# A change to a kernel

A Trainium2 kernel in raw Bass. Each change is traced through the code before it is run; then its result is given, and at the end why.

## The inputs

From the reference program:

~~~python
kernel_name = 'mk_sandwich_d2_jaxref_r8_c09c84'
~~~

The reference program's inputs, by name, type and shape:

~~~text
L0_attn_x: float32 [16, 512, 128]
L0_attn_w_qkv: float32 [3072, 128]
L0_attn_w_out: float32 [128, 1024]
L0_ffn_centroids: float32 [8, 128]
L0_ffn_ln_g: float32 [128]
L0_ffn_ln_b: float32 [128]
L0_ffn_w1: float32 [8, 128, 512]
L0_ffn_b1: float32 [8, 512]
L0_ffn_w2: float32 [8, 512, 128]
L0_ffn_b2: float32 [8, 128]
L1_attn_Wqkv: float32 [128, 384]
L1_attn_bqkv: float32 [384]
L1_attn_Wout: float32 [128, 128]
L1_attn_bout: float32 [128]
L1_ffn_W1: float32 [128, 512]
L1_ffn_b1: float32 [512]
L1_ffn_quantum_phases: float32 [512]
L1_ffn_quantum_weights_real: float32 [512]
L1_ffn_quantum_weights_imag: float32 [512]
L1_ffn_W2: float32 [512, 128]
L1_ffn_b2: float32 [128]
~~~

## The kernel

This version passes the check below. Parts that the changes do not touch are left out, as marked.

~~~python
from collections import namedtuple
from contextlib import ExitStack
import numpy as np
import concourse.bass as bass
from concourse import mybir
F32 = mybir.dt.float32
F32R = mybir.dt.float32r
BF16 = mybir.dt.bfloat16
I32 = mybir.dt.int32
ALU = mybir.AluOpType
ACT = mybir.ActivationFunctionType
AX_X = mybir.AxisListType.X
# ... lines 13 to 16 left out
def l0_attention(nc, x_in, w_l0, wo_l0, rope_l0, masks_q, masks_k, ident_in, x1, mean, comb1):
    NB, T, C = x_in.shape
    NT = T // 128
    HD = 64
    PAIRS = wo_l0.shape[1]
# ... lines 22 to 25 left out
    QD = 32
# ... lines 27 to 30 left out
    x_v = x_in.rearrange("b (t p) c -> b p t c", p=128)
    with ExitStack() as ctx:
        def sb(name, shape, dt=F32):
            return ctx.enter_context(nc.sbuf_tensor("a_" + name, shape, dt))
        def ps(name, shape):
            return ctx.enter_context(nc.psum_tensor("a_" + name, shape, F32))
        def sem(name):
            return ctx.enter_context(nc.semaphore("a_" + name))
# ... lines 39 to 44 left out
        ident = sb("ident", [128, 128])
        identb = sb("identb", [128, 128], BF16)
        ones = sb("ones", [128, QD])
        xpre = sb("xpre", [128, NT, C])
        xres = sb("xres", [128, NT, C])
        turn = sb("turn", [128, T])
# ... lines 51 to 71 left out
        comb = sb("comb", [128, NT])
# ... lines 73 to 83 left out
        loaded = sem("loaded")
# ... lines 85 to 124 left out
        NLOADS = 4
# ... lines 126 to 144 left out
        def use_of(b, k, s, what, left):
            u = uses.index((what, s))
            last = left + s <= PAIRS
# ... lines 148 to 155 left out
        def program(engine, step):
            many = 10 * PAIRS
# ... lines 158 to 170 left out
        def _(sp):
            sp.dma_start(xpre[:], x_v[0]).then_inc(xpre_in, 16)
            sp.dma_start(ident[:], ident_in).then_inc(ident_loaded, 16)
            sp.dma_start(w_whole, w_l0).then_inc(w_loaded, 16)
            sp.dma_start(rope[:], rope_l0).then_inc(loaded, 16)
            sp.dma_start(mq[:], masks_q).then_inc(loaded, 16)
            sp.dma_start(mk[:], masks_k).then_inc(loaded, 16)
            sp.dma_start(wo_sb[:], wo_l0).then_inc(loaded, 16)
            sp.wait_ge(proj_done, 1)
            sp.dma_start(xpre[:], x_v[1]).then_inc(xpre_in, 16)
            sp.dma_start(xres[:], x_v[0]).then_inc(xres_in, 16)
            def step(b, k, s, before, left):
# ... lines 183 to 189 left out
                if due(s, LOAD_X, before, left):
# ... lines 191 to 194 left out
                    sp.dma_start(xpre[:], x_v[e]).then_inc(xpre_in, 16)
                if due(s, LOAD_RES, before, left) and before >= LOAD_RES + PAIRS:
                    e = batch_of(b, s, LOAD_RES)
                    sp.wait_ge(x1_ready, e)
                    sp.dma_start(xres[:], x_v[e]).then_inc(xres_in, 16)
            program(sp, step)
        @block.gpsimd
        def _(pool):
            nc.gpsimd.memset(neg_half[:], -0.5).then_inc(const_set, 1)
            nc.gpsimd.memset(ones[:], 1.0).then_inc(const_set, 1)
            for k in range(2):
                nc.gpsimd.memset(kB[k][:, 0:WIN], 0.0).then_inc(const_set, 1)
            def factors(b):
                pool.wait_ge(stats1, b + 1)
                nc.gpsimd.tensor_tensor(comb[:], ve[:], neg_half[:], ALU.pow).then_inc(comb_ready, 1)
            def sum_factors(b):
                pool.wait_ge(sum_stats, b + 1)
                nc.gpsimd.tensor_tensor(comb1[:, bass.ds(NT * b, NT)], ve3[:], neg_half[:], ALU.pow).then_inc(sum_step, 1)
# ... lines 213 to 217 left out
            pool.wait_ge(loaded, 16 * NLOADS)
            def step(b, k, s, before, left):
                n = PAIRS * b + s
                if alive(0, before, left):
                    pool.wait_ge(swapped[s % 2], 64 * (PAIRS // 2 * b + s // 2 + 1))
                    for side in range(2):
                        nc.gpsimd.tensor_tensor(other[s % 2][:, side, :], other[s % 2][:, side, :], rope[:, 1, :],
                                                ALU.mult).then_inc(rope2_done, 1)
# ... lines 226 to 239 left out
        def _(act):
# ... lines 241 to 252 left out
            nc.scalar.copy(identb[:], ident[:]).then_inc(identb_ready, 1)
# ... lines 254 to 308 left out
        def _(dve):
            def statistics(b):
# ... lines 311 to 320 left out
                nc.vector.tensor_scalar(ve[:], mv1[:, :, 1], 1.0 + 1e-6, 1e-11, ALU.mult, ALU.add).then_inc(stats1, 1)
# ... lines 322 to 327 left out
            def turned_low(b, k):
                dve.wait_ge(xnT_hi_ready, b + 1)
                nc.vector.tensor_tensor(xnT_lo[k][:], turn[:], xnT_hi[k][:], ALU.subtract).then_inc(xnT_ready, 1)
# ... lines 331 to 334 left out
            nc.vector.tensor_tensor(w_lo[:], w_whole, w_hi[:], ALU.subtract).then_inc(w_ready, 1)
            dve.wait_ge(loaded, 16 * NLOADS)
# ... lines 337 to 348 left out
            def output(b):
# ... lines 350 to 356 left out
                nc.vector.tensor_tensor(x1[:, bass.ds(NT * b, NT), :], ysb[:], xres[:], ALU.add).then_inc(x1_ready, 1)
            def sum_statistics(b):
# ... lines 359 to 372 left out
                nc.vector.tensor_scalar(ve3[:], mv3[:, :, 1], 1.0 + 1e-5, 1e-10, ALU.mult, ALU.add).then_inc(sum_stats, 1)
            def step(b, k, s, before, left):
                n = PAIRS * b + s
                if alive(0, before, left):
                    if before >= 4:
                        dve.wait_ge(st_done, 2 * (n - 3))
                    for side, (what, dst) in enumerate((("q", qT[s % 4]), ("k", kT[s % 4]))):
                        use, bank, _ = use_of(b, k, s, what, left)
                        dve.wait_ge(copied, use + 1)
                        nc.vector.tensor_tensor(dst[:], proj[bank][:, 0:T], rope[:, 0, :], ALU.mult).then_inc(rope_done, 1)
                if due(s, LOW_X, before, left):
                    turned_low(batch_of(b, s, LOW_X), 1 - k)
                if s % 2 == 1 and alive(LAG_REST, before, left):
                    quad, _ = quad_of(b, s, LAG_REST)
                    dve.wait_ge(av_done, 2 * quad + 2)
                    nc.vector.tensor_tensor(oT[:, 2 * ((s - LAG_REST) // 2 % 2) + 1, :], o_ps[:, 0:T], rden[:],
                                            ALU.mult).then_inc(norm_done, 1)
# ... lines 390 to 414 left out
                if s % 2 == 0 and alive(LAG_HEAD, before, left):
# ... lines 416 to 418 left out
                    nc.vector.tensor_tensor(oT[:, 2 * ((s - LAG_HEAD) // 2 % 2), :], o_ps[:, 0:T], rden[:],
                                            ALU.mult).then_inc(norm_done, 1)
            program(dve, step)
        @block.tensor
        def _(pe):
# ... lines 424 to 461 left out
            pe.wait_ge(loaded, 16 * NLOADS)
# ... lines 463 to 520 left out
            def sums(k_p):
                for t in range(NT):
                    for i in range(4):
                        ins = nc.tensor.matmul(o_ps[QD * i:QD * (i + 1), 128 * t:128 * t + widths[t]], ones[:],
# ... lines 525 to 536 left out
            def step(b, k, s, before, left):
# ... lines 538 to 574 left out
                    pe.wait_ge(exp_done, 8 * quad + 8)
                    if before >= LAG_SUM + 2:
                        pe.wait_ge(norm_done, 2 * quad)
                    sums(chunk % 2)
                if s % 2 == 0 and alive(LAG_HEAD, before, left):
                    quad, chunk = quad_of(b, s, LAG_HEAD)
                    pe.wait_ge(rden_done, quad + 1)
                    if chunk == 0:
                        use, _, _ = use_of(b if s >= LAG_HEAD else b - 1, k, V_FIRST - 1, "v", left + s - V_FIRST + 1)
# ... lines 584 to 596 stand in the diff
        def ps(name, shape):
            return ctx.enter_context(nc.psum_tensor("b_" + name, shape, F32))
        def sem(name):
            return ctx.enter_context(nc.semaphore("b_" + name))
        cent = sb("cent", [128, E])
        gamma = sb("gamma", [128, 1])
        beta = sb("beta", [128, 1])
# ... lines 604 to 609 stand in the diff
        sign = sb("sign", [128, E, TILES], I32)
        key = sb("key", [128, E, TILES], I32)
        half_i = sb("half_i", [128, E, TILES], I32)
        half_j = sb("half_j", [128, E, TILES], I32)
        hi1 = sb("hi1", [128, E, TILES])
        lo1 = sb("lo1", [128, E, TILES])
        free = sb("free", [128, TILES])
        place = sb("place", [128, TILES])
        a1 = sb("a1", [128, TILES])
# ... lines 619 to 624 left out
        run = sb("run", [128, TILES])
# ... lines 626 to 629 left out
        first = sb("first", [128, TIES])
# ... lines 631 to 642 left out
        all_ps = ps("all", [128, 512])
        loaded = sem("loaded")
        zz_ready = sem("zz_ready")
        zz_turned = sem("zz_turned")
        nT_ready = sem("nT_ready")
        sc_done = sem("sc_done")
        sc_kept = sem("sc_kept")
        chain = sem("chain")
        cnt_ready = sem("cnt_ready")
# ... lines 652 to 660 stand in the diff
            for m in range(4):
                one(m, m % 2)
            with engine.Fori(2, GROUPS // 2) as i:
                for k in range(2):
                    one(2 * i + k, k)
        def at_least(m, n):
            return not isinstance(m, int) or m >= n
        block = ctx.enter_context(nc.Block())
        @block.sync
        def _(sp):
            sp.dma_start(cent[:], cent_t).then_inc(loaded, 16)
            sp.dma_start(gamma[:], ln_g).then_inc(loaded, 16)
            sp.dma_start(beta[:], ln_b).then_inc(loaded, 16)
# ... lines 674 to 686 stand in the diff
            def one(m, k):
                act.wait_ge(zz_turned, m + 1)
                if at_least(m, 2):
                    act.wait_ge(sc_done, m - 1)
                nc.scalar.activation(nT[k][:], tp[k][:], ACT.Identity, bias=beta[:], scale=gamma[:]).then_inc(nT_ready, 1)
            groups(act, one)
        @block.tensor
        def _(pe):
            pe.wait_ge(loaded, 16 * NLOADS)
            def scores(m, k):
# ... lines 697 to 699 left out
                for t in range(G4):
                    ins = nc.tensor.matmul(sp_ps[k][:, t * E:(t + 1) * E], nT[k][:, t * 128:(t + 1) * 128], cent[:],
                                           start=True, stop=True)
                ins.then_inc(sc_done, 1)
            def one(m, k):
                pe.wait_ge(zz_ready, m + 1)
                if at_least(m, 2):
                    pe.wait_ge(nT_ready, m - 1)
                for t in range(G4):
                    ins = nc.tensor.transpose(tp[k][:, t * 128:(t + 1) * 128], zz[k][:, t, :], ident[:])
                ins.then_inc(zz_turned, 1)
                if at_least(m, 1):
                    scores(m - 1, 1 - k)
            groups(pe, one)
            scores(GROUPS - 1, 1)
            def ranks(flags, n):
                pe.wait_ge(tied_ready, n)
                nc.tensor.matmul(pre_ps[:, 0:TILES], before[:], flags[:], start=True, stop=True)
                nc.tensor.matmul(all_ps[:, 0:TILES], ones[:], flags[:], start=True, stop=True).then_inc(rank_ready, 1)
            with pe.Fori(0, E - 1) as e:
                for n in range(CNT):
                    pe.wait_ge(cnt_ready, CNT * e + n + 1)
                    nc.tensor.matmul(tot[:, 0:TIES], ones[:], count[:], start=True, stop=True).then_inc(tot_ready, 1)
                ranks(tied, 2 * e + 1)
                ranks(taken, 2 * e + 2)
            ranks(taken, 2 * (E - 1) + 1)
        @block.vector
        def _(dve):
# ... lines 728 to 733 left out
            nc.vector.memset(free[:], 1.0)
            nc.vector.memset(place[:], 0.0)
# ... lines 736 to 741 left out
            for k in range(TIES):
                nc.vector.memset(first[:, k:k + 1], float((k + 1) * 4 ** (DIGITS - 1) + 1))
            def kept(m, k):
                dve.wait_ge(sc_done, m + 1)
                nc.vector.tensor_copy(score[:, :, bass.ds(m * G4, G4)],
                                      sp_ps[k][:, 0:G4 * E].rearrange("p (t e) -> p e t", e=E)).then_inc(sc_kept, 1)
            def one(m, k):
                if at_least(m, 2):
                    dve.wait_ge(zz_turned, m - 1)
                for u in range(G4):
                    t = m * G4 + u
                    ins = nc.vector.tensor_scalar(zz[k][:, u, :], x1[:, t, :], mean[:, bass.ds(t, 1)],
                                                  comb[:, bass.ds(t, 1)], ALU.subtract, ALU.mult)
                ins.then_inc(zz_ready, 1)
                if at_least(m, 2):
                    kept(m - 2, k)
# ... lines 758 to 769 left out
            def expert(e, last):
# ... lines 771 to 780 left out
                def search(values, needed, thr):
                    nc.vector.memset(thr[:], 1.0)
                    link(nc.vector.tensor_copy(tries[:], first[:]))
                    for d in reversed(range(DIGITS)):
# ... lines 785 to 794 left out
                        if d:
                            ins = nc.vector.scalar_tensor_tensor(tries[:], digit[:].to_broadcast([128, TIES]),
                                                                 float(4 ** d), tries_base[:], ALU.mult, ALU.add)
                            step[0] += 2
                            ins.then_inc(chain, 1)
                            nc.vector.scalar_tensor_tensor(thr[:], digit[:], float(4 ** d), thr[:],
                                                           ALU.mult, ALU.add).then_inc(chain, 1)
                            dve.wait_ge(chain, PER * e + done + step[0] - 1)
                        else:
                            link(nc.vector.scalar_tensor_tensor(thr[:], digit[:], 1.0, thr[:], ALU.mult, ALU.add))
                def ranked(flags_done, n):
                    flags_done.then_inc(tied_ready, 1)
                    dve.wait_ge(rank_ready, n)
                    link(nc.vector.tensor_tensor_scan(run[:], one_col[:], all_ps[:, 0:TILES], 0.0, ALU.mult, ALU.add))
                    link(nc.vector.tensor_tensor(run[:], run[:], all_ps[:, 0:TILES], ALU.subtract))
                    link(nc.vector.tensor_tensor(rank[:], run[:], pre_ps[:, 0:TILES], ALU.add))
                if last:
                    ins = nc.vector.tensor_copy(taken[:], free[:])
                    ranked(ins, 2 * e + 1)
                else:
                    link(nc.vector.tensor_tensor(a1[:], hi1[:, e, :], free[:], ALU.mult))
# ... lines 816 to 819 left out
                    link(nc.vector.tensor_tensor(need[1][:], need[0][:], tot[:, 0:1], ALU.subtract))
                    link(nc.vector.tensor_tensor(b1[:], eq[:], lo1[:, e, :], ALU.mult))
# ... lines 822 to 824 left out
                    nc.vector.tensor_tensor(need[2][:], need[1][:], tot[:, 0:1], ALU.subtract)
                    ins = nc.vector.tensor_scalar(tied[:], b1[:], thr[1][:], None, ALU.is_equal)
                    ranked(ins, 2 * e + 1)
                    link(nc.vector.scalar_tensor_tensor(eq[:], rank[:], need[2][:], tied[:], ALU.is_lt, ALU.mult))
                    link(nc.vector.tensor_tensor(above[:], above[:], above2[:], ALU.add))
                    link(nc.vector.tensor_tensor(eq[:], eq[:], above[:], ALU.add))
                    ins = nc.vector.tensor_copy(taken[:], eq[:])
                    ranked(ins, 2 * e + 2)
                link(nc.vector.scalar_tensor_tensor(run[:], rank[:], base[:], taken[:], ALU.add, ALU.mult))
                nc.vector.tensor_tensor(place[:], place[:], run[:], ALU.add)
                nc.vector.tensor_tensor(free[:], free[:], taken[:], ALU.subtract)
# ... lines 836 to 847 stand in the diff
    NF = F // 128
# ... lines 849 to 854 stand in the diff
        def sb(name, shape, dt=F32):
            return ctx.enter_context(nc.sbuf_tensor("c_" + name + "_", shape, dt))
        def ps(name, shape):
            return ctx.enter_context(nc.psum_tensor("c_" + name + "_", shape, F32))
        def sem(name):
            return ctx.enter_context(nc.semaphore("c_" + name))
        gamma = sb("gamma", [128, 1])
        beta = sb("beta", [128, 1])
        ident = sb("ident", [128, 128])
# ... lines 864 to 867 left out
        xs = [sb(f"xs_{k}", [128, NT, C]) for k in range(U)]
# ... lines 869 to 871 left out
        comb = [sb(f"comb_{k}", [128, NT]) for k in range(U)]
# ... lines 873 to 877 left out
        hT = [sb(f"hT_{k}", [128, CH]) for k in range(2)]
        gT = [sb(f"gT_{k}", [128, NF, CH]) for k in range(2)]
        yT = sb("yT", [128, CH])
# ... lines 881 to 887 left out
        in_ps = [ps(f"in_{k}", [128, CH]) for k in range(2)]
        h_ps = [ps(f"h_{k}", [128, CH]) for k in range(2)]
        y_ps = [ps(f"y_{k}", [128, CH]) for k in range(2)]
        back_ps = [ps(f"back_{k}", [128, CH]) for k in range(2)]
        loaded = sem("loaded")
        w_in = [sem(f"w_in{k}") for k in range(2)]
        xs_in = [sem(f"xs_in{k}") for k in range(U)]
# ... lines 895 to 912 left out
        def chunks(engine, one):
            for u in range(U):
                one(0, u, u == 0, False)
            with engine.Fori(1, TURNS - 1) as i:
                for u in range(U):
                    one(i, u, False, False)
            for u in range(U):
                one(TURNS - 1, u, False, True)
        block = ctx.enter_context(nc.Block())
        @block.sync
        def _(sp):
            def weights(e, k):
                sp.dma_start(w1[k][:], w1_d[e]).then_inc(w_in[k], 16)
# ... lines 926 to 941 stand in the diff
                        sp.wait_ge(yT_ready, c + 1)
                        weights(2 * (i + 1) + u // 2, u // 2)
                    sp.wait_ge(x2_ready, c + 1)
# ... lines 945 to 953 stand in the diff
        def _(pool):
            nc.gpsimd.memset(neg_half[:], -0.5).then_inc(const_set, 1)
            pool.wait_ge(const_set, 1)
            def factors(c, k):
                pool.wait_ge(stats, c + 1)
                nc.gpsimd.tensor_tensor(comb[k][:], vb[:], neg_half[:], ALU.pow).then_inc(comb_ready, 1)
                nc.gpsimd.tensor_tensor(rstd[k][:], va[:], neg_half[:], ALU.pow).then_inc(rstd_ready, 1)
# ... lines 961 to 975 stand in the diff
            def turn_in(c, k):
                act.wait_ge(turned, c + 1)
                nc.scalar.activation(hT[k % 2][:], in_ps[k % 2][:], ACT.Identity, bias=beta[:],
                                     scale=gamma[:]).then_inc(hT_ready, 1)
            act.wait_ge(loaded, 16 * 3)
            turn_in(0, 0)
            def second(c, u):
                act.wait_ge(y_done, c + 1)
                nc.scalar.activation(yT[:], y_ps[u % 2][:], ACT.Identity, bias=b2[u // 2][:]).then_inc(yT_ready, 1)
            def one(i, u, first, last):
                c = U * i + u
                w = u // 2
                if u % 2 == 0:
                    act.wait_ge(w_in[w], 64 * (i + 1))
                for f in range(NF):
                    act.wait_ge(h_done, NF * c + f + 1)
                    nc.scalar.activation(gT[u % 2][:, f, :], h_ps[f % 2][:], ACT.Gelu_apprx_tanh,
                                         bias=b1[w][:, f:f + 1]).then_inc(gelu_done, 1)
                    if f == 1 and not first:
                        second(c - 1, (u - 1) % U)
                    if f == 2 and not (last and u == U - 1):
                        turn_in(c + 1, u + 1)
            chunks(act, one)
            second(U * TURNS - 1, U - 1)
        @block.vector
        def _(dve):
            def statistics(c, i, k):
                dve.wait_ge(xs_in[k], 16 * (i + 1))
                for t in range(NT):
                    last = nc.vector.bn_stats(st[k % 2][:, t, :], xs[k][:, t, :])
                last.then_inc(stat_step, 1)
                dve.wait_ge(stat_step, 3 * c + 1)
                nc.vector.memset(mark[:], 0.0)
                for t in range(NT):
                    last = nc.vector.bn_aggr(mv[k][:, t, :], st[k % 2][:, t, :])
                last.then_inc(stat_step, 1)
# ... lines 1012 to 1016 left out
                nc.vector.scalar_tensor_tensor(vb[:], va[:], 1e-5, mv[k][:, :, 1], ALU.mult, ALU.add).then_inc(stats, 1)
            def normalised(c, k):
                dve.wait_ge(comb_ready, c + 1)
                for t in range(NT):
                    last = nc.vector.tensor_scalar(zz[k % 2][:, t, :], xs[k][:, t, :], mv[k][:, t, 0:1],
                                                   comb[k][:, t:t + 1], ALU.subtract, ALU.mult)
                last.then_inc(zz_ready, 1)
            def plain(c, k):
                dve.wait_ge(rstd_ready, c + 1)
                for t in range(NT):
                    nc.vector.tensor_scalar(z[k][:, t, :], xs[k][:, t, :], mv[k][:, t, 0:1],
                                            rstd[k][:, t:t + 1], ALU.subtract, ALU.mult)
# ... lines 1029 to 1056 left out
            def one(i, u, first, last):
                c = U * i + u
                if not first:
                    output_statistics(c - 1, (u - 1) % U)
                if not (last and u >= U - 2):
                    statistics(c + 2, i + (u + 2) // U, (u + 2) % U)
                if not first:
                    output(c - 1, (u - 1) % U)
                if not (last and u >= U - 2):
                    dve.wait_ge(turned, c + 1)
                    normalised(c + 2, (u + 2) % U)
                if not (last and u == U - 1):
                    plain(c + 1, (u + 1) % U)
# ... lines 1070 to 1073 left out
        def _(pe):
            def turn_in(c, k):
                pe.wait_ge(zz_ready, c + 1)
                for t in range(NT):
                    last = nc.tensor.transpose(in_ps[k % 2][:, t * 128:(t + 1) * 128], zz[k % 2][:, t, :], ident[:])
                last.then_inc(turned, 1)
            pe.wait_ge(loaded, 16 * 3)
# ... lines 1081 to 1095 left out
            def one(i, u, first, last):
                c = U * i + u
                w = u // 2
                if u % 2 == 0:
                    pe.wait_ge(w_in[w], 64 * (i + 1))
                pe.wait_ge(hT_ready, c + 1)
                for f in range(NF):
                    if f >= 2 or not first:
                        pe.wait_ge(gelu_done, NF * c + f - 1)
                    nc.tensor.matmul(h_ps[f % 2][:], w1[w][:, f * 128:(f + 1) * 128], hT[u % 2][:],
                                     start=True, stop=True).then_inc(h_done, 1)
                    if f == 1 and not first:
                        second(c - 1, (u - 1) % U)
                    if f == 2 and not first:
                        turn_back(c - 1, (u - 1) % U)
                    if f == 2 and not (last and u == U - 1):
                        turn_in(c + 1, u + 1)
# ... lines 1113 to 1115 left out
def l1_attention(nc, x, pos, sorted_rows, mean, rstd, wqk_d, wv_d, bqk_d, bv_d, wo_d, bo_d, rope_d, ident_in):
    _, TILES, C = x.shape
    NT = 4
    T = NT * 128
# ... lines 1120 to 1122 left out
    HP = H // 2
# ... lines 1124 to 1149 left out
    with ExitStack() as ctx:
        def sb(name, shape, dt=F32):
            return ctx.enter_context(nc.sbuf_tensor("d_" + name + "_", shape, dt))
        def ps(name, shape):
            return ctx.enter_context(nc.psum_tensor("d_" + name + "_", shape, F32))
        def sem(name):
            return ctx.enter_context(nc.semaphore("d_" + name))
# ... lines 1157 to 1159 left out
        ones = sb("ones", [2 * HP, T], BF16)
# ... lines 1161 to 1164 left out
        ident = sb("ident", [128, 128])
# ... lines 1166 to 1168 left out
        whole = [sb(f"whole{k}", [128, T]) for k in range(2)]
        rest = [sb(f"rest{k}", [128, T]) for k in range(2)]
        part = [sb(f"part{k}", [128, 3, T], BF16) for k in range(2)]
# ... lines 1172 to 1202 left out
        loaded = sem("loaded")
# ... lines 1204 to 1239 left out
        NLOADS = 8
# ... lines 1241 to 1283 left out
        S_EACH, S_COUNT_EACH, T_EACH = STEPS + len(FOR_DVE), 2 * STEPS + len(FOR_DVE), 2 * STEPS + len(FOR_ACT)
# ... lines 1285 to 1302 left out
        def _(sp):
            for dst, src in ((ident, ident_in), (wqk, wqk_d), (bqk, bqk_d), (rope, rope_d), (wv, wv_d),
                             (wo, wo_d), (bv, bv_d.to_broadcast([128, C])), (bo, bo_d.to_broadcast([128, C]))):
                sp.dma_start(dst[:], src).then_inc(loaded, 16)
            sp.wait_ge(const_set, 8)
            for k in range(2):
                sp.dma_start(ks[k][SHIFT:SHIFT + 65:64, :, :], ones[:]).then_inc(stack_set, 16)
            def stack(e, side, p, slots):
# ... lines 1311 to 1315 left out
                for slot in slots:
                    for a in range(2):
                        row = 64 * a + HD * slot
                        sp.dma_start(dst[row:row + HD, :, :],
                                     part[side][64 * a:64 * a + 64, p, :]).then_inc(stacked[e.k], 16)
# ... lines 1321 to 1337 left out
        def _(pool):
            def gather(group, tiles):
                for t in tiles:
                    pool.indirect_dma_start(out=x[:, t, :], out_offset=None, in_=sorted_rows,
                                            in_offset=bass.IndirectOffsetOnAxis(ap=pos[:, t:t + 1], axis=0)
# ... lines 1343 to 1348 left out
            nc.gpsimd.memset(ones[:], 1.0).then_inc(const_set, 1)
# ... lines 1350 to 1352 left out
            def rope_product(e, c):
                pool.wait_ge(t_read, t_done_by(f"q{c}", e))
                nc.gpsimd.tensor_tensor(prod[:, c, :], prod[:, c, :], rope[:, c, :], ALU.mult).then_inc(roped, 1)
# ... lines 1356 to 1370 left out
            def rests(e, side):
                pool.wait_ge(part1, 2 * e.n + side + 1)
                nc.gpsimd.tensor_tensor(rest[side][:], whole[side][:], part[side][:, 0, :],
                                        ALU.subtract).then_inc(rest_ready, 1)
            def third_parts(e, side):
                pool.wait_ge(part2, 2 * e.n + side + 1)
                nc.gpsimd.tensor_tensor(part[side][:, 2, :], rest[side][:], part[side][:, 1, :],
                                        ALU.subtract).then_inc(part3, 1)
# ... lines 1379 to 1427 left out
        def _(act):
            act.wait_ge(loaded, 16 * NLOADS)
# ... lines 1430 to 1438 left out
            def read(what, e):
                first = isinstance(e.n, int) and e.n < 1
# ... lines 1441 to 1461 left out
            def step(turn, n):
# ... lines 1463 to 1477 left out
                for side in range(2):
                    e = of(turn, n, FIRST_PART[side])
                    if e is not None:
# ... lines 1481 to 1483 left out
                        nc.scalar.copy(part[side][:, 0, :], whole[side][:]).then_inc(part1, 1)
                    e = of(turn, n, SECOND_PART[side])
                    if e is not None:
                        act.wait_ge(rest_ready, 2 * e.n + side + 1)
                        nc.scalar.copy(part[side][:, 1, :], rest[side][:]).then_inc(part2, 1)
            turns(act, step)
        @block.vector
        def _(dve):
# ... lines 1492 to 1525 left out
            def quotients(e, g):
# ... lines 1527 to 1534 left out
                nc.vector.tensor_tensor(quot[:, :, cols].rearrange("p t (h d) -> p t h d", d=HD), got[:, :, :, 0:HD],
                                        rden[:].rearrange("p t (h o) -> p t h o", o=1).to_broadcast([128, NT, GH, HD]),
                                        ALU.mult).then_inc(s_read, 1)
# ... lines 1538 to 1612 left out
            dve.wait_ge(loaded, 16 * NLOADS)
# ... lines 1614 to 1616 left out
        def _(pe):
            def s_room(what, e):
                place = counted(s_place, S_EACH, what, e)
                if not (isinstance(place, int) and place < 2):
                    pe.wait_ge(s_read, place - 1)
            def t_room(what, e):
                place = counted(t_place, T_EACH, what, e)
                if not (isinstance(place, int) and place < 3):
                    pe.wait_ge(t_read, place - 2)
# ... lines 1626 to 1726 left out
            pe.wait_ge(loaded, 16 * NLOADS)
# ... lines 1728 to 1730 left out
def l1_ffn(nc, x, mean, rstd, w1_d, b1_d, phase_d, real_d, imag_d, w2_d, b2_d, ident_in, out):
    _, TILES, C = x.shape
    NT = 4
    CH = NT * 128
    NCH = TILES // NT
    F = w1_d.shape[1]
    NF = F // 128
    U = 2
    TURNS = NCH // U
# ... lines 1740 to 1747 left out
    with ExitStack() as ctx:
        def sb(name, shape, dt=F32):
            return ctx.enter_context(nc.sbuf_tensor("e_" + name + "_", shape, dt))
        def ps(name, shape):
            return ctx.enter_context(nc.psum_tensor("e_" + name + "_", shape, F32))
        def sem(name):
            return ctx.enter_context(nc.semaphore("e_" + name))
# ... lines 1755 to 1762 left out
        ident = sb("ident", [128, 128])
# ... lines 1764 to 1767 left out
        whole = sb("whole", [128, NF])
# ... lines 1769 to 1794 left out
        loaded = sem("loaded")
# ... lines 1796 to 1799 left out
        factors = sem("factors")
# ... lines 1801 to 1817 left out
        NLOADS = 8
        def chunks(engine, one):
            for c in range(2 * U):
                one(c, c // U, c % U, c, NCH - c)
            with engine.Fori(2, TURNS - 1) as i:
                for u in range(U):
                    one(U * i + u, i, u, NCH, NCH)
            for u in range(U):
                one(NCH - U + u, TURNS - 1, u, NCH, U - u)
        block = ctx.enter_context(nc.Block())
        @block.sync
        def _(sp):
            for dst, src in ((ident, ident_in), (w1, w1_d), (phase, phase_d), (b1, b1_d), (real, real_d), (imag, imag_d),
                             (b2, b2_d), (w2, w2_d.rearrange("(f p) c -> p f c", p=128))):
                sp.dma_start(dst[:], src).then_inc(loaded, 16)
# ... lines 1833 to 1837 left out
            for u in range(U):
                sp.wait_ge(stored[u], 16 * TURNS)
        @block.gpsimd
        def _(pool):
# ... lines 1842 to 1844 left out
            def scaling(c, k):
# ... lines 1846 to 1850 left out
                nc.gpsimd.tensor_tensor(shift2[k][:], nm2[:], rstd2[k][:], ALU.mult).then_inc(rstd2_step, 1)
            def sums(c, k, stores):
# ... lines 1853 to 1855 left out
                nc.gpsimd.tensor_tensor(xo[k][:], yn[k][:], x[:, bass.ds(NT * c, NT), :], ALU.add).then_inc(x_ready, 1)
            def one(c, turn, k, before, left):
                if before >= 1:
                    scaling(c - 1, 1 - k)
                if before >= 2:
                    sums(c - 2, k, turn - 1 if before >= 2 * U else None)
# ... lines 1862 to 1866 left out
        def _(act):
# ... lines 1868 to 1882 left out
            act.wait_ge(factors, 1)
# ... lines 1884 to 1895 left out
            def one(c, turn, k, before, left):
                for f in range(NF):
                    angle(c, f)
                    if f >= 1:
                        sin(c, f - 1)
                    elif before >= 1:
                        sin(c - 1, NF - 1)
                    if f >= 2:
                        relu(c, k, f - 2)
                    elif before >= 1:
                        relu(c - 1, 1 - k, NF + f - 2)
                    if f == 1 and before >= 2:
                        rows(c - 2, k)
                    if f == 2 and left > 1:
                        turn_in(c + 1, 1 - k)
# ... lines 1911 to 1917 left out
        def _(dve):
# ... lines 1919 to 1933 left out
            dve.wait_ge(loaded, 16 * NLOADS)
# ... lines 1935 to 1944 left out
            nc.vector.tensor_tensor(quarter[:], quarter[:], whole[:], ALU.subtract).then_inc(angles, 1)
# ... lines 1946 to 1950 left out
            nc.vector.scalar_tensor_tensor(offset[:], b1[:], 0.1 * INV, theta[:], ALU.mult, ALU.add).then_inc(factors, 1)
            dve.wait_ge(factors, 1)
# ... lines 1953 to 1967 left out
            def fraction(c, f):
                k = f % 2
                dve.wait_ge(turns_ready, NF * c + f + 1)
                nc.vector.tensor_scalar(near[k][:], turns[f][:], MAGIC, MAGIC, ALU.add,
                                        ALU.subtract).then_inc(near_ready, 1)
                dve.wait_ge(near_ready, NF * c + f + 1)
                nc.vector.tensor_tensor(frac[k][:], turns[f][:], near[k][:], ALU.subtract).then_inc(frac_ready, 1)
            def combine(c, f):
# ... lines 1976 to 1978 left out
                nc.vector.scalar_tensor_tensor(pre[f % 2][:], sn[f % 2][:], gain[:, f:f + 1], h_ps[f][:],
                                               ALU.mult, ALU.add).then_inc(pre_ready, 1)
            def one(c, turn, k, before, left):
                for f in range(NF):
                    fraction(c, f)
                    if f >= 1:
                        combine(c, f - 1)
                    elif before >= 1:
                        combine(c - 1, NF - 1)
                    if f == 1 and left > U:
                        normalised(c + U, k)
                    if f == NF - 1 and before >= 1:
                        statistics(c - 1, 1 - k)
            chunks(dve, one)
# ... lines 1993 to 1995 left out
        def _(pe):
            def turn_in(c, k):
# ... lines 1998 to 2000 left out
                for t in range(NT):
                    ins = nc.tensor.transpose(in_ps[:, t * 128:(t + 1) * 128], zz[k][:, t, :], ident[:])
                ins.then_inc(turned, 1)
            pe.wait_ge(loaded, 16 * NLOADS)
# ... lines 2005 to 2024 left out
            def one(c, turn, k, before, left):
                for f in range(NF):
                    hidden(c, k, f)
                    if f >= LAG_Y:
                        second(c, k, f - LAG_Y)
                    elif before >= 1:
                        second(c - 1, 1 - k, NF + f - LAG_Y)
                    if f == 1 and left > 1:
                        turn_in(c + 1, 1 - k)
            chunks(pe, one)
            for f in range(NF - LAG_Y, NF):
# ... lines 2036 to 2053 stand in the diff
               a["ident"], out)
def l0_constants(T, head_dim, window):
    half = head_dim // 2
    inv_freq = np.float32(1.0) / np.power(np.float32(10000.0), np.arange(0, head_dim, 2, dtype=np.float32) / np.float32(head_dim))
    freqs = np.outer(np.arange(T, dtype=np.float32), inv_freq.astype(np.float32))
    cos, sin = np.cos(freqs).T, np.sin(freqs).T
    rope = np.stack([np.concatenate([cos, cos] * 2), np.concatenate([-sin, sin] * 2)], axis=1).astype(np.float32)
    tiles, part, band = T // 128, 64, 64 + window
    half = np.arange(2)[None, None, :, None, None]
    row = np.arange(part)[None, :, None, None, None]
    tile = np.arange(tiles)[None, None, None, :, None]
    col = np.arange(band)[None, None, None, None, :] + np.zeros((2, 1, 1, 1, 1), np.int64)
    key = 128 * tile + part * half - window + col
    seen_q = (row <= col) & (col <= row + window) & (key >= 0)
    masks_q = np.where(seen_q, 0.0, MASKED).astype(np.float32).reshape(128, 2, tiles * band)
    ahead = col - row + 0 * key
    seen_k = (ahead >= 0) & (ahead <= window)
    masks_k = np.where(seen_k, 0.0, MASKED).astype(np.float32).reshape(128, 2, tiles * band)
    return np.ascontiguousarray(rope), masks_q, masks_k
def l1_constants(T, heads, head_dim):
    inv_freq = np.float32(1.0) / np.power(np.float32(10000.0), np.arange(0, head_dim, 2, dtype=np.float32) / np.float32(head_dim))
    freqs = np.outer(np.arange(T, dtype=np.float32), inv_freq.astype(np.float32))
    cos, sin = np.cos(freqs).T, np.sin(freqs).T
    cos2 = np.tile(np.repeat(np.concatenate([cos, cos]), heads // 2, axis=0), (2, 1))
    sin2 = np.tile(np.repeat(np.concatenate([-sin, sin]), heads // 2, axis=0), (2, 1))
    scale = head_dim ** -0.5
    return np.stack([cos2 * scale, sin2 * scale, cos2, sin2], axis=1).astype(np.float32)
def by_dimension(w, heads, head_dim, swapped):
    w = w.reshape(*w.shape[:-1], heads // 2, 2, head_dim)
    if swapped:
        w = np.roll(w, head_dim // 2, axis=-1)
    return np.moveaxis(w, -3, -1).reshape(*w.shape[:-3], heads * head_dim)
def l1_weights(wqkv, bqkv, heads):
    c = wqkv.shape[0]
# ... lines 2088 to 2090 left out
    w = np.stack([by_dimension(a, heads, d, s) for a in (q, k) for s in (False, True)], axis=1)
    b = np.stack([by_dimension(a, heads, d, s) for a in (bq, bk) for s in (False, True)], axis=1)
    return w, b, v, bv.reshape(1, c)
def kernel(L0_attn_x, L0_attn_w_qkv, L0_attn_w_out, L0_ffn_centroids, L0_ffn_ln_g, L0_ffn_ln_b, L0_ffn_w1, L0_ffn_b1,
# ... lines 2095 to 2101 left out
    def give(name, array):
        array = np.ascontiguousarray(array)
        arrays[name] = array
        a[name] = nc.dram_tensor(name, array.shape, mybir.dt.from_np(array.dtype), kind="ExternalInput").ap()
    def columns(v):
        return np.asarray(v).reshape(-1, 128).T
    x = np.asarray(L0_attn_x)
    B, T, C = x.shape
    bf = ml_dtypes.bfloat16
    give("x", x)
# ... lines 2112 to 2117 stand in the diff
    give("l0_rope", rope)
    give("l0_masks_q", masks_q.astype(bf))
    give("l0_masks_k", masks_k.astype(bf))
    E, _, F = np.asarray(L0_ffn_w1).shape
    give("centroids", np.asarray(L0_ffn_centroids).T)
    give("ln_g", columns(L0_ffn_ln_g))
    give("ln_b", columns(L0_ffn_ln_b))
    give("e_w1", np.asarray(L0_ffn_w1))
    give("e_b1", np.asarray(L0_ffn_b1).reshape(E, F // 128, 128).transpose(0, 2, 1))
    give("e_w2", np.asarray(L0_ffn_w2))
    give("e_b2", np.asarray(L0_ffn_b2).reshape(E, C, 1))
    wqk, bqk, wv, bv = l1_weights(np.asarray(L1_attn_Wqkv), np.asarray(L1_attn_bqkv), L1_HEADS)
    give("l1_wqk", wqk)
    give("l1_bqk", bqk)
    give("l1_wv", wv)
    give("l1_bv", bv)
    give("l1_wo", np.asarray(L1_attn_Wout))
    give("l1_bo", np.asarray(L1_attn_bout).reshape(1, C))
    give("l1_rope", l1_constants(T, L1_HEADS, C // L1_HEADS))
    give("f_w1", np.asarray(L1_ffn_W1))
    give("f_b1", columns(L1_ffn_b1))
    give("f_phase", columns(L1_ffn_quantum_phases))
    give("f_real", columns(L1_ffn_quantum_weights_real))
    give("f_imag", columns(L1_ffn_quantum_weights_imag))
    give("f_w2", np.asarray(L1_ffn_W2))
    give("f_b2", np.tile(np.asarray(L1_ffn_b2), 4).reshape(1, 4, C))
    out = nc.dram_tensor("out_0_dram", x.shape, F32, kind="ExternalOutput").ap()
    program(nc, a, out.rearrange("b t c -> (b t) c"), B, T, C)
    return _run(nc, [arrays], core_ids=[0]).results[0]["out_0_dram"]
~~~

## The check

Each version is built for the chip and then run in the instruction-level simulator with its race detector on. The run must end, and the outputs must be finite and agree with the reference within bounds. A version can fail by a data race, a semaphore race, a deadlock, NaN or inf, wrong values, a read of memory that it has not written, or a refusal by the build. The simulator fills memory that was never written with NaN and refuses most reads of bytes that still belong to an earlier tile. The race detector takes semaphore waits and drains, with what follows from them, as order. Queue order serves between TensorE's matmuls and transposes, except in the row-tile case below; on another engine it does not order a compute instruction's write after an earlier compute instruction's read, whatever the distance. It also counts as data races, when nothing orders them, two engines on one PSUM bank and 32-partition quadrant, reads included; two matmuls from different row tiles of one tiling mode into one bank and quadrant; and two Pool instructions in which different Q7 cores both read or both write the same 16 partitions, the cores being counted from each operand's start partition. A wait on an engine's compute instruction covers its earlier compute instructions. Most reads of SBUF or PSUM bytes last written under another tensor's name are refused, padding included.

## Change 1, to the kernel above

~~~diff
--- before.py
+++ after.py
@@ -584,13 +584,14 @@
                         pe.wait_ge(copied, use + 1)
                     weighted_values(chunk, k if s >= LAG_HEAD else 1 - k, chunk % 2, 0)
             program(pe, step)
-def routing(nc, x1, pos, mean, comb, cent_t, ln_g, ln_b, ident_in, ones_in, before_in, sorted_x):
+def routing(nc, x1, pos, pos_parts, placed, mean, comb, cent_t, ln_g, ln_b, ident_in, ones_in, before_in, spare_in, sorted_x):
     _, TILES, C = x1.shape
     E = cent_t.shape[1]
     CAP = TILES * 128 // E
     G4 = 4
     DIGITS = 8
     TIES = 3
+    EARLY = E // 2
     with ExitStack() as ctx:
         def sb(name, shape, dt=F32):
             return ctx.enter_context(nc.sbuf_tensor("b_" + name, shape, dt))
@@ -604,6 +605,9 @@
         ident = sb("ident", [128, 128])
         ones = sb("ones", [128, 128], BF16)
         before = sb("before", [128, 128], BF16)
+        spare = sb("spare", [128, TILES])
+        away = sb("away", [128, TILES])
+        part = sb("part", [128, TILES])
         zz = [sb(f"zz{k}", [128, G4, C]) for k in range(2)]
         nT = [sb(f"nT{k}", [128, G4 * 128]) for k in range(2)]
         score = sb("score", [128, E, TILES])
@@ -652,9 +656,9 @@
         tot_ready = sem("tot_ready")
         tied_ready = sem("tied_ready")
         rank_ready = sem("rank_ready")
-        pos_ready = sem("pos_ready")
-        scattered = sem("scattered")
-        NLOADS = 6
+        early_ready = sem("early_ready")
+        part_step = sem("part_step")
+        NLOADS = 7
         CNT = 2 * DIGITS + 2
         GROUPS = TILES // G4
         def groups(engine, one):
@@ -674,13 +678,14 @@
             sp.dma_start(ident[:], ident_in).then_inc(loaded, 16)
             sp.dma_start(ones[:], ones_in).then_inc(loaded, 16)
             sp.dma_start(before[:], before_in).then_inc(loaded, 16)
+            sp.dma_start(spare[:], spare_in).then_inc(loaded, 16)
         @block.gpsimd
         def _(pool):
-            pool.wait_ge(pos_ready, 1)
+            pool.wait_ge(early_ready, 1)
             for t in range(TILES):
-                pool.indirect_dma_start(out=sorted_x, out_offset=bass.IndirectOffsetOnAxis(ap=pos[:, t:t + 1], axis=0),
-                                        in_=x1[:, t, :], in_offset=None).then_inc(scattered, 16)
-            pool.wait_ge(scattered, 16 * TILES)
+                pool.indirect_dma_start(out=sorted_x,
+                                        out_offset=bass.IndirectOffsetOnAxis(ap=pos_parts[0][:, t:t + 1], axis=0),
+                                        in_=x1[:, t, :], in_offset=None).then_inc(placed[0], 16)
         @block.scalar
         def _(act):
             act.wait_ge(loaded, 16 * NLOADS)
@@ -836,12 +841,25 @@
                 link(nc.vector.tensor_scalar(base[:], base[:], float(CAP), None, ALU.add))
                 assert last or (step[0] == PER and totals[0] == CNT)
             PER = 6 * DIGITS + 14
-            with dve.Fori(0, E - 1) as e:
+            def part_link(n, ins):
+                ins.then_inc(part_step, 1)
+                dve.wait_ge(part_step, n)
+            with dve.Fori(0, EARLY) as e:
+                expert(e, False)
+            dve.wait_ge(loaded, 16 * NLOADS)
+            part_link(1, nc.vector.tensor_tensor(away[:], free[:], spare[:], ALU.mult))
+            part_link(2, nc.vector.tensor_tensor(part[:], place[:], away[:], ALU.add))
+            nc.vector.tensor_copy(pos_parts[0][:], part[:]).then_inc(early_ready, 1)
+            with dve.Fori(EARLY, E - 1) as e:
                 expert(e, False)
             expert(E - 1, True)
-            nc.vector.tensor_copy(pos[:], place[:]).then_inc(pos_ready, 1)
-def expert_ffn(nc, sorted_x, w1_d, b1_d, w2_d, b2_d, ln_g, ln_b, ident_in, sorted_out):
-    N, C = sorted_x.shape
+            nc.vector.tensor_copy(pos[:], place[:])
+            part_link(3, nc.vector.tensor_tensor(part[:], place[:], spare[:], ALU.add))
+            part_link(4, nc.vector.tensor_tensor(part[:], part[:], away[:], ALU.subtract))
+            nc.vector.tensor_copy(pos_parts[1][:], part[:])
+def expert_ffn(nc, x1, late_pos, placed, sorted_x, w1_d, b1_d, w2_d, b2_d, ln_g, ln_b, ident_in, sorted_out):
+    _, TILES, C = x1.shape
+    N = TILES * 128
     E, _, F = w1_d.shape
     CH = 512
     NT = CH // 128
@@ -849,6 +867,8 @@
     U = 4
     TURNS = N // CH // U
     assert N // E == 2 * CH
+    assert TURNS == 4
+    EARLY_CHUNKS = N // CH // 2
     x_v = sorted_x.rearrange("(n p t) c -> n p t c", p=128, t=NT)
     o_v = sorted_out.rearrange("(n p t) c -> n p t c", p=128, t=NT)
     with ExitStack() as ctx:
@@ -926,16 +946,15 @@
                 sp.dma_start(w2[k][:], w2_d[e].rearrange("(f p) c -> p f c", p=128)).then_inc(w_in[k], 16)
                 sp.dma_start(b1[k][:], b1_d[e]).then_inc(w_in[k], 16)
                 sp.dma_start(b2[k][:], b2_d[e]).then_inc(w_in[k], 16)
-            sp.dma_start(xs[0][:], x_v[0]).then_inc(xs_in[0], 16)
-            sp.dma_start(xs[1][:], x_v[1]).then_inc(xs_in[1], 16)
             sp.dma_start(gamma[:], ln_g).then_inc(loaded, 16)
             sp.dma_start(beta[:], ln_b).then_inc(loaded, 16)
             sp.dma_start(ident[:], ident_in).then_inc(loaded, 16)
             weights(0, 0)
-            for u in range(2, U):
+            weights(1, 1)
+            sp.wait_ge(placed[0], 16 * TILES)
+            for u in range(U):
                 sp.dma_start(xs[u][:], x_v[u]).then_inc(xs_in[u], 16)
-            weights(1, 1)
-            def turn(i, last):
+            def turn(i, last, first_late=False):
                 for u in range(U):
                     c = U * i + u
                     if u % 2 and not last:
@@ -945,9 +964,12 @@
                     sp.dma_start(o_v[c], xs[u][:]).then_inc(stored, 16)
                     if not last:
                         sp.wait_ge(stored, 16 * (c + 1))
+                        if first_late and u == 0:
+                            sp.wait_ge(placed[1], 16 * TILES)
                         sp.dma_start(xs[u][:], x_v[c + U]).then_inc(xs_in[u], 16)
-            with sp.Fori(0, TURNS - 1) as i:
-                turn(i, False)
+            turn(0, False)
+            turn(1, False, True)
+            turn(2, False)
             turn(TURNS - 1, True)
             sp.wait_ge(stored, 16 * U * TURNS)
         @block.gpsimd
@@ -961,15 +983,23 @@
             def factor_of_output(c):
                 pool.wait_ge(var2_ready, c + 1)
                 nc.gpsimd.tensor_tensor(rstd2[:], ve2[:], neg_half[:], ALU.pow).then_inc(rstd2_ready, 1)
+            def late(first, many):
+                for t in range(first, first + many):
+                    pool.indirect_dma_start(out=sorted_x,
+                                            out_offset=bass.IndirectOffsetOnAxis(ap=late_pos[:, t:t + 1], axis=0),
+                                            in_=x1[:, t, :], in_offset=None).then_inc(placed[1], 16)
+            SHARE = TILES // EARLY_CHUNKS
+            late(0, SHARE)
             factors(0, 0)
             factors(1, 1)
-            def one(i, u, first, last):
-                c = U * i + u
-                if not first:
+            for c in range(U * TURNS):
+                many = SHARE // 2 if c < EARLY_CHUNKS - 1 else 0
+                if c:
                     factor_of_output(c - 1)
-                if not (last and u >= U - 2):
-                    factors(c + 2, (u + 2) % U)
-            chunks(pool, one)
+                late(SHARE * (c + 1), many)
+                if c + 2 < U * TURNS:
+                    factors(c + 2, (c + 2) % U)
+                late(SHARE * (c + 1) + many, many)
             factor_of_output(U * TURNS - 1)
         @block.scalar
         def _(act):
@@ -2036,18 +2066,21 @@
                 second(NCH - 1, 1, f)
 def program(nc, a, out, B, T, C):
     TILES = B * T // 128
-    sorted_x = nc.dram_tensor("sorted_x", (B * T, C), F32).ap()
+    sorted_x = nc.dram_tensor("sorted_x", (2 * B * T, C), F32).ap()
     sorted_x2 = nc.dram_tensor("sorted_x2", (B * T, C), F32).ap()
     with ExitStack() as ctx:
         x = ctx.enter_context(nc.sbuf_tensor("x_tokens", [128, TILES, C], F32))
         pos = ctx.enter_context(nc.sbuf_tensor("pos", [128, TILES], I32))
+        pos_parts = [ctx.enter_context(nc.sbuf_tensor(f"pos_part{k}", [128, TILES], I32)) for k in range(2)]
+        placed = [ctx.enter_context(nc.semaphore(f"placed{k}")) for k in range(2)]
         mean = ctx.enter_context(nc.sbuf_tensor("mean", [128, TILES], F32))
         comb = ctx.enter_context(nc.sbuf_tensor("comb", [128, TILES], F32))
         rstd = ctx.enter_context(nc.sbuf_tensor("rstd", [128, TILES], F32))
         l0_attention(nc, a["x"], a["l0_w"], a["l0_wo"], a["l0_rope"], a["l0_masks_q"], a["l0_masks_k"], a["ident"], x,
                      mean, comb)
-        routing(nc, x, pos, mean, comb, a["centroids"], a["ln_g"], a["ln_b"], a["ident"], a["ones"], a["before"], sorted_x)
-        expert_ffn(nc, sorted_x, a["e_w1"], a["e_b1"], a["e_w2"], a["e_b2"], a["ln_g"], a["ln_b"], a["ident"], sorted_x2)
+        routing(nc, x, pos, pos_parts, placed, mean, comb, a["centroids"], a["ln_g"], a["ln_b"], a["ident"], a["ones"],
+                a["before"], a["spare"], sorted_x)
+        expert_ffn(nc, x, pos_parts[1], placed, sorted_x, a["e_w1"], a["e_b1"], a["e_w2"], a["e_b2"], a["ln_g"], a["ln_b"], a["ident"], sorted_x2)
         l1_attention(nc, x, pos, sorted_x2, mean, rstd, a["l1_wqk"], a["l1_wv"], a["l1_bqk"], a["l1_bv"], a["l1_wo"], a["l1_bo"],
                      a["l1_rope"], a["ident"])
         l1_ffn(nc, x, mean, rstd, a["f_w1"], a["f_b1"], a["f_phase"], a["f_real"], a["f_imag"], a["f_w2"], a["f_b2"],
@@ -2112,6 +2145,7 @@
     give("ident", np.eye(128, dtype=np.float32))
     give("ones", np.ones((128, 128), bf))
     give("before", np.triu(np.ones((128, 128)), 1).astype(bf))
+    give("spare", (B * T + np.arange(B * T)).reshape(-1, 128).T.astype(np.float32))
     give("l0_w", np.asarray(L0_attn_w_qkv).T)
     give("l0_wo", np.asarray(L0_attn_w_out).reshape(C, -1, 4, 2, 32).transpose(2, 4, 1, 3, 0).reshape(128, -1, C))
     rope, masks_q, masks_k = l0_constants(T, L0_HEAD, L0_WINDOW)
~~~

### Trace

1. The hunks in order.
- `routing` signature: gains `pos_parts`, `placed`, `spare_in`; sets `EARLY = E // 2`.
- New SBUF tiles `spare`, `away`, `part`, each [128, TILES].
- Semaphores: `pos_ready` and `scattered` become `early_ready` and `part_step`; `NLOADS` goes 6 to 7.
- Sync: one more load. Pool: scatters by `pos_parts[0]`, increments `placed[0]`, and its final wait is gone.
- Vector: the expert loop is split at EARLY, and two index tables are computed.
- `expert_ffn`: x loads wait on `placed[0]`, turns are unrolled, `placed[1]` is waited on, and pool issues `late` scatters.
- `program`: `sorted_x` doubles to 2*B*T rows; new `pos_parts`, `placed`. `kernel`: a new input `spare`.

2. Sizes. `assert N // E == 2 * CH` gives N/E = 1024, and `TURNS = N // CH // U` is asserted to be 4, so N = 4·4·512 = 8192. Then E = 8, TILES = 64, CAP = 1024, EARLY = 4, EARLY_CHUNKS = 8, SHARE = 8. `sorted_x` has 16384 rows. The SBUF growth is 3·256 + 2·256 bytes per partition, which is small.

3. Load count in `routing`. Seven loads raise `loaded` to 112 = 16·NLOADS, and vector runs `dve.wait_ge(loaded, 16 * NLOADS)` before reading `spare`. Closed by that line.

4. Is the split vector loop numbered consistently? e runs 0..3, then 4..6, then the Python value 7. Waits use `PER * e` and `2 * e + 1`, and `with pe.Fori(0, E - 1)` still runs 0..6. The two `part_link` calls between increment only `part_step`, never `chain`. The counts stay consistent.

5. Vector hazards around the split. Each expert ends in `link(...base...)`, a waited instruction after the writes of `place` and `free`, so the read of `free` for `away` is ordered. `part_link(1)` and `part_link(2)` wait before their results are used. The copy into `pos_parts[0]` reads `part`; the next write of `part` is `part_link(3)`, after many waited links of experts 4..7, and a wait covers earlier instructions. No fault here.

6. Early table by hand. At the split, `free` is 0 for tokens of experts 0..3 and 1 for the others. `away = free*spare`; `part = place + away`. An early token gets `place` (0..4095). A late token still has place = 0, so it gets spare = 8192 + idx, where `spare[p, t]` is 8192 + 128t + p. All indices are distinct and below 16384. This table is sound.

7. Late table by hand. `part = place + spare`, then `part - away`. A late token: place + spare − spare = place, 4096..8191, correct. An early token has away = 0, so it gets place + spare = 8192 + idx + place. Does anything clear `place` for early tokens? `place[:], place[:], run[:], ALU.add` only adds, with `run` multiplied by `taken`. Nothing clears it. The dump row is therefore 8192 + idx + place, not 8192 + idx. Example: idx 100, place 2000 gives 10292, the row that the early table assigned to token 2100 if that token is late.

8. Consequence one, collisions. Early scatters write rows 8192 + idx of late tokens; `late` scatters write 8192 + idx + place of early tokens. With 4096 tokens in each class, a shared row among the first 1024 indices is practically certain. Two early tokens with equal idx + place also hit one row, in different or the same scatter.

9. Does anything order these writes? The removed line `pool.wait_ge(scattered, 16 * TILES)` was pool's completion wait. In `expert_ffn` only sync executes `sp.wait_ge(placed[0], 16 * TILES)`. Pool issues `late(0, SHARE)` before `factors(0, 0)`, whose `stats` wait would carry that order back through `xs_in`. So tiles 0..7 of the late scatter go out with no printed wait on the early scatters. The Trainium skill's DMA page states that two DMAs on the same queue or engine are not ordered in their writes, and that only the completion semaphore is. The block boundary between the two functions orders engines on its face; no printed line has it wait for these DMAs. Unless it does, writes to the same DRAM rows are unordered.

10. Later late scatters: the pairs within `late` are also mutually unordered, since nothing on pool waits on `placed[1]` between them, and their dump rows repeat as step 8 shows. The same DMA page warns that indices must be unique even within one DMA.

11. Consequence two, bounds. 8192 + idx + place reaches 16384 once idx + place ≥ 8192. With place ≤ 4095 this needs idx ≥ 4097, so tile 32 or later. Early tokens with large idx and large place exist for any ordinary routing, so rows up to about 20478 are addressed in a 16384-row tensor, and no bound is given in the call. Tile 32 is issued at `late(SHARE * (c + 1), many)` with c = 3, well after tiles 0..7.

12. Sync reads against late scatters. x chunks 0..7 cover rows 0..4095; late writes touch 4096 and up. Chunk 8 is loaded at c = 4, i = 1, u = 0, guarded by `first_late` and `sp.wait_ge(placed[1], 16 * TILES)`. Counts: late issues 8, then 4 + 4 for c = 0..6, giving 64 tiles and 1024 = 16·64. Pool reaches c = 6 through `factor_of_output(5)`. Chunk 5's output statistics need only chunks up to 7 to be loaded, while sync waits after storing chunk 4; chunks 5..7 were loaded in turn 0. No deadlock shows. Output values read by the layer are rows below 8192, so the dump rows do not corrupt them.

13. Weighing. Two faults follow from the same arithmetic: unordered writes to shared dump rows, met from the first late tiles, and out-of-bounds rows from tile 32 on. The collision comes earlier, independent of schedule, since no wait joins the pairs. The forecast is a data race on `sorted_x`, with an out-of-bounds access as the next candidate.

Verdict before the run: it fails with a data race (chance of passing: 9 in 100).

### Result

The version failed with a data race.

~~~text
RaceCondition: Single-core race (core 0)
WRITE(sorted_x) without proper synchronization with prior op WRITE(sorted_x) that updates placed1 to 16, but this WRITE only waited on placed1 >= 0. Both are SDMA packets (numbered per (queue, engine) ring, over the whole run, in the order their producers registered them): prior is packet #64 on SWDGE queue 0 (qPoolDynamic) engine 4; current is packet #71 on SWDGE queue 0 (qPoolDynamic) engine 4: same ring (engine 4), but no packet from #64 up to (not including) #71 carries DMB or WB, and a bit on the later packet itself orders nothing before it. Remedy: DMB or WB on the earlier packet (or one [cut]
Prior Instruction I-11128 :  PL DMACopy out=[dt.float32@sorted_x_set:[[128, 16384], [1, 128]]] in=[dt.float32@x_tokens_set:[[8192, 128], [1, 128]], dt.int32@pos_part1_set:[[64, 128], [1, 1]], R[Pool_last_index_11126]] queue=qPoolDynamic mode=Copy oob_is_err=True cce_op=AluOpType.bypass single_packet=False ant_dge_precooked=False  update:S[placed1]+=16
Current Instruction I-11149 :  PL DMACopy out=[dt.float32@sorted_x_set:[[128, 16384], [1, 128]]] in=[dt.float32@x_tokens_set+896:[[8192, 128], [1, 128]], dt.int32@pos_part1_set+7:[[64, 128], [1, 1]], R[Pool_last_index_11147]] queue=qPoolDynamic mode=Copy oob_is_err=True cce_op=AluOpType.bypass single_packet=False ant_dge_precooked=False  update:S[placed1]+=16
~~~

## Trying a fix

Steps 7, 8 and 10 found it. `I-11128` and `I-11149` are late tiles 0 and 7 (`pos_part1_set+7`, `x_tokens_set+896`, 896 = 7·128), packets #64 and #71, sharing a `sorted_x` dump row. The remedy is cut; `part_link(3)` must stop keeping early tokens' `place`.

~~~diff
--- before.py
+++ after.py
@@ -855,6 +855,6 @@
             expert(E - 1, True)
             nc.vector.tensor_copy(pos[:], place[:])
-            part_link(3, nc.vector.tensor_tensor(part[:], place[:], spare[:], ALU.add))
-            part_link(4, nc.vector.tensor_tensor(part[:], part[:], away[:], ALU.subtract))
+            part_link(3, nc.vector.tensor_tensor(away[:], place[:], spare[:], ALU.add))
+            part_link(4, nc.vector.tensor_tensor(part[:], away[:], part[:], ALU.subtract))
             nc.vector.tensor_copy(pos_parts[1][:], part[:])
 def expert_ffn(nc, x1, late_pos, placed, sorted_x, w1_d, b1_d, w2_d, b2_d, ln_g, ln_b, ident_in, sorted_out):
~~~

`part` keeps the early table until `part_link(4)`. An early token then gets place + spare - place = spare, a late one place + spare - spare = place. All rows of both tables are distinct and below 16384, so unordered scatters share none, and the bounds fault goes too. Overwriting `away` follows the wait of `part_link(2)`. Semaphore counts and space stay unchanged. What remains is a fault hidden in the later turns or at the block boundaries. Chance of passing: 88 in 100.

The patched version deadlocked.

~~~text
DeadlockException: Deadlock detected!
simulate(): machine quiescent with 20 timeline(s) still parked — deadlock:
  core 0 I-11064: parked on SemWait { wait: SyncWait { sync_type: semaphore, id: 101, ant_name: Some("placed1"), wait_mode: sem_ge_imm, wait_value: Some(1024), wait_reg: None }, receive_overhead_ns: 0 }
  core 0 I-11343: parked on SemWait { wait: SyncWait { sync_type: semaphore, id: 165, ant_name: Some("c_stats"), wait_mode: sem_ge_imm, wait_value: Some(9), wait_reg: None }, receive_overhead_ns: 35 }
  core 0 I-11344: parked on DeviceAcquire { device: Engine { engine: Pool, component: WAIT_STAGE }, role: OTHER, parts: DeviceParts { mask: 65535, mode: 0 } }
  core 0 I-11346: parked on DeviceAcquire { device: Engine { engine: Pool, component: WAIT_STAGE }, role: OTHER, parts: DeviceParts { mask: 65535, mode: 0 } }
[cut]
~~~

### A second try, on top of the first

The first cause was right: the race is gone, and a deadlock that it hid now shows, one that step 12 missed. `I-11064` awaits `placed1` at 1024, which is sync's `first_late` wait before chunk 8 is loaded. `I-11343` awaits `c_stats` at 9: that is `factors(8, 0)`, as `pool.wait_ge(stats, c + 1)` has c = 8. The loop reaches it at c = 6, with 8 + 6·8 + 4 = 60 late scatters issued; the last four, for 1024 = 16·64, come after it. But `statistics(8)` waits for chunk 8. The closing `late(SHARE * (c + 1) + many, many)` behind `factors` set this off. The message is cut after the parked Pool entries. A repair has to put all 64 scatters before `factors(8)`; moving both halves one place earlier does so and keeps them spread.

~~~diff
--- before.py
+++ after.py
@@ -995,10 +995,10 @@
             for c in range(U * TURNS):
                 many = SHARE // 2 if c < EARLY_CHUNKS - 1 else 0
+                late(SHARE * (c + 1), many)
                 if c:
                     factor_of_output(c - 1)
-                late(SHARE * (c + 1), many)
+                late(SHARE * (c + 1) + many, many)
                 if c + 2 < U * TURNS:
                     factors(c + 2, (c + 2) % U)
-                late(SHARE * (c + 1) + many, many)
             factor_of_output(U * TURNS - 1)
         @block.scalar
~~~

At c = 6 the last four scatters now follow `factor_of_output(5)`. Its statistics come before `statistics(8)` on the vector engine and need only chunks loaded in turn 0, so `placed1` reaches 1024 and chunk 8 loads. The total stays 8 + 7·8 = 64, with the same rows and no new buffer. The second half of the layer and the gather into `x` have not run yet, so a further hidden fault is the remaining risk. Chance of passing: 88 in 100.

The patched version passed the check.

The run after the first try confirms the table hunk against the race; the run after the second confirms both hunks together in the simulator (the patched version was not run on a chip). The patch cures both faults and gives up that `factors(c + 2, ...)` ran between the two halves. The first try's "`part_link(3)` must stop keeping early tokens' `place`" is false: the patched line still forms place + spare, and `part_link(4)` subtracts `part`, which for an early token is `place`.

## Why change 1 failed

The rule, from the message and the Trainium skill's DMA page, is that, with no drain between them, neither one ring nor two engines order two DMAs' writes; unless a completion wait or, within a ring, a DMB or WB on the earlier packet or one between stands between them, their rows have to be distinct. Before the change the 64 scatters used the single table `pos`, a copy of `place`, whose rows were distinct, and pool waited on `scattered` before any chunk was loaded.

The second fault's rule is that a scatter which a load awaits may not stand, in its queue, behind a wait on that load's result. Before the change Pool issued every scatter in `routing`, ahead of the first `factors` wait.

On a chip the raced rows, all ≥ 8192, are never read. The same arithmetic reaches row 20478 of 16384, and the deadlock stands in the code, so a run would be harmed (not run).

The trace in hindsight. Steps 7, 8 and 10 decided it: the uncleared `place`, the shared dump rows and the unordered late pairs. The reported pair is the late against late one of step 10, not the early against late pair that step 9 puts first. The message names no early packet, so the block boundary likely ordered those.

Step 12 is false where it says "No deadlock shows". It counted 64 tiles but did not set the last four against the `factors` wait in front of them, so `placed[1]` stops at 960. The first failing run stopped before that point, and the run after the first try showed it.

The bounds fault of step 11 recounts correctly (8192 + 8191 + 4095 = 20478), and no run reported it. The patched version has neither the race, the deadlock nor the bounds fault.

To carry over. When a scatter is split into two with dump rows for the unused tokens, recompute both index tables per token class for distinctness and bounds. Check also that every scatter a load waits for is issued before its queue waits on that load's result.
